# A change to a kernel

A Trainium2 kernel in Tile for eight cores. Each change is traced through the code before it is run; then its result is given, and at the end why.

## The inputs

From the reference program:

~~~python
kernel_name = 'mk_adaln_ffn_d1_seqx_r4_ca6032'
~~~

The reference program's inputs, by name, type and shape, before any split over the cores:

~~~text
x: bfloat16 [8, 512, 256]
cond_256: bfloat16 [8, 64]
L0_cond_q_right: bfloat16 [4, 64]
L0_cond_spectral_gate: bfloat16 [1, 1, 1, 64]
L0_ffn_W_in: bfloat16 [256, 256]
L0_ffn_b_in: bfloat16 [256]
L0_ffn_W_gate: bfloat16 [256, 8]
L0_ffn_b_gate: bfloat16 [8]
L0_ffn_W1: bfloat16 [8, 256, 1024]
L0_ffn_b1: bfloat16 [8, 1024]
L0_ffn_W2: bfloat16 [8, 1024, 256]
L0_ffn_b2: bfloat16 [8, 256]
L0_ffn_W_out: bfloat16 [256, 256]
L0_ffn_b_out: bfloat16 [256]
~~~

## The kernel

This version passes the check below.

~~~python
import concourse.bass as bass
import concourse.tile as tile
from concourse import mybir
BF = mybir.dt.bfloat16
F32 = mybir.dt.float32
ALU = mybir.AluOpType
ACT = mybir.ActivationFunctionType
AX = mybir.AxisListType
PSUM = bass.MemoryType.PSUM
def input_shard_spec():
    return {"x": (("core_a", "core_b", "hbm"), None, None)}
def kernel(tc, ins, outs):
    nc = tc.nc
    out = outs[0]
    ins = {k: v[:] for k, v in ins.items()}
    x = ins["x"]
    with (
        tc.sbuf_pool(name="const", bufs=1) as cp,
        tc.sbuf_pool(name="work", bufs=3) as wp,
        tc.psum_pool(name="ps", bufs=5) as pp,
        tc.psum_pool(name="acc", bufs=1) as pacc,
    ):
        condT = cp.tile([128, 8], BF, name="condT")
        qT = cp.tile([128, 4], BF, name="qT")
        gT = cp.tile([128, 1], BF, name="gT")
        with nc.allow_non_contiguous_dma("tiny transposed loads"):
            for h in range(2):
                s = slice(64 * h, 64 * h + 64)
                nc.scalar.dma_start(out=condT[s, :], in_=ins["cond_256"].rearrange("r d -> d r"))
                nc.scalar.dma_start(out=qT[s, :], in_=ins["L0_cond_q_right"].rearrange("r d -> d r"))
                nc.scalar.dma_start(out=gT[s, :], in_=ins["L0_cond_spectral_gate"].rearrange("a b c d -> d (a b c)"))
        x_sb = cp.tile([128, 4, 256], BF, name="x_sb")
        nc.sync.dma_start(out=x_sb[:], in_=x[0].rearrange("(i p) d -> p i d", p=128))
        win = cp.tile([128, 2, 256], BF, name="win")
        nc.sync.dma_start(out=win[:], in_=ins["L0_ffn_W_in"].rearrange("(k p) c -> p k c", p=128))
        wgate = cp.tile([128, 2, 8], BF, name="wgate")
        nc.sync.dma_start(out=wgate[:], in_=ins["L0_ffn_W_gate"].rearrange("(k p) c -> p k c", p=128))
        bin_ = cp.tile([128, 2], BF, name="bin_")
        with nc.allow_non_contiguous_dma("bias columns"):
            nc.sync.dma_start(out=bin_[:], in_=ins["L0_ffn_b_in"].rearrange("(k p) -> p k", p=128))
        bgate = cp.tile([1, 8], BF, name="bgate")
        nc.sync.dma_start(out=bgate[:], in_=ins["L0_ffn_b_gate"].unsqueeze(0))
        W1 = [cp.tile([128, 2, 1024], BF, name=f"w1_{e}") for e in range(8)]
        W2 = [cp.tile([128, 8, 256], BF, name=f"w2_{e}") for e in range(8)]
        b1 = cp.tile([128, 8, 8], BF, name="b1")
        b2 = cp.tile([8, 256], BF, name="b2")
        wout = cp.tile([128, 2, 256], BF, name="wout")
        bout = cp.tile([1, 256], BF, name="bout")
        with nc.allow_non_contiguous_dma("bias columns"):
            nc.gpsimd.dma_start(out=b1[:], in_=ins["L0_ffn_b1"].rearrange("e (t p) -> p e t", p=128))
        nc.gpsimd.dma_start(out=b2[:], in_=ins["L0_ffn_b2"])
        nc.gpsimd.dma_start(out=wout[:], in_=ins["L0_ffn_W_out"].rearrange("(k p) c -> p k c", p=128))
        nc.gpsimd.dma_start(out=bout[:], in_=ins["L0_ffn_b_out"].unsqueeze(0))
        for e in range(8):
            nc.sync.dma_start(out=W1[e][:], in_=ins["L0_ffn_W1"][e].rearrange("(k p) c -> p k c", p=128))
            nc.sync.dma_start(out=W2[e][:], in_=ins["L0_ffn_W2"][e].rearrange("(k p) c -> p k c", p=128))
        identf = cp.tile([128, 128], F32, name="identf")
        nc.gpsimd.memset(identf[:], 0.0)
        nc.gpsimd.affine_select(out=identf[:], in_=identf[:], pattern=[[-1, 128]], compare_op=ALU.not_equal, fill=1.0, base=0, channel_multiplier=1)
        ident = cp.tile([128, 128], BF, name="ident")
        nc.gpsimd.tensor_copy(ident[:], identf[:])
        identd = cp.tile([128, 64], F32, name="identd")
        nc.gpsimd.tensor_add(identd[:], identf[:, 0:64], identf[:, 64:128])
        ones = cp.tile([128, 128], BF, name="ones")
        nc.vector.memset(ones[:], 1.0)
        cf = cp.tile([128, 8], F32, name="cf")
        sq = cp.tile([128, 8], F32, name="sq")
        ss = cp.tile([128, 2], F32, name="ss")
        qf = cp.tile([128, 4], F32, name="qf")
        nc.vector.tensor_copy(cf[:], condT[:])
        nc.vector.tensor_copy(qf[:], qT[:])
        nc.vector.tensor_mul(sq[:], cf[:], cf[:])
        nc.vector.reduce_sum(ss[:, 0:1], sq[:], axis=AX.X)
        nc.vector.tensor_mul(sq[:, 0:4], qf[:], qf[:])
        nc.vector.reduce_sum(ss[:, 1:2], sq[:, 0:4], axis=AX.X)
        nc.vector.tensor_scalar_add(ss[:], ss[:], 1e-8)
        scl = cp.tile([128, 1], F32, name="scl")
        nc.vector.tensor_mul(scl[:], ss[:, 0:1], ss[:, 1:2])
        nc.scalar.sqrt(scl[:], scl[:])
        nc.vector.reciprocal(scl[:], scl[:])
        nc.vector.tensor_mul(scl[:], scl[:], gT[:])
        Lm = cp.tile([128, 16], F32, name="Lm")
        Rm = cp.tile([128, 16], F32, name="Rm")
        def put(eng, m, start, step, n, src, sign):
            dst = m[:, start : start + step * (n - 1) + 1 : step]
            eng.tensor_scalar_mul(dst, src.to_broadcast([128, n]) if n > 1 else src, float(sign))
        for (k, st, sp, n, sg) in [(0, 0, 5, 4, 1), (1, 4, 10, 2, 1), (1, 1, 10, 2, -1), (2, 7, 1, 2, 1), (2, 2, 11, 2, -1), (3, 9, 3, 2, 1), (3, 3, 3, 2, -1)]:
            put(nc.vector, Lm, st, sp, n, cf[:, k : k + 1], sg)
        for (k, st, sp, n, sg) in [(0, 0, 5, 4, 1), (1, 1, 13, 2, 1), (1, 4, 7, 2, -1), (2, 2, 5, 2, 1), (2, 8, 5, 2, -1), (3, 3, 6, 2, 1), (3, 6, 6, 2, -1)]:
            put(nc.vector, Rm, st, sp, n, qf[:, k : k + 1], sg)
        prod = cp.tile([128, 4, 4, 4], F32, name="prod")
        nc.vector.tensor_mul(
            prod[:],
            Lm[:].rearrange("p (i k) -> p i k", k=4).unsqueeze(2).to_broadcast([128, 4, 4, 4]),
            Rm[:].rearrange("p (k j) -> p j k", k=4).unsqueeze(1).to_broadcast([128, 4, 4, 4]),
        )
        A = cp.tile([128, 4, 4], F32, name="A")
        nc.vector.reduce_sum(A[:], prod[:], axis=AX.X)
        AA = cp.tile([128, 2, 4], F32, name="AA")
        nc.vector.tensor_scalar_mul(AA[0:64], A[0:64, 0:4:2, :], scl[0:64])
        nc.vector.tensor_scalar_mul(AA[64:128], A[64:128, 1:4:2, :], scl[64:128])
        T = cp.tile([128, 8, 64], F32, name="T")
        nc.vector.tensor_mul(
            T[:],
            identd[:].unsqueeze(1).to_broadcast([128, 8, 64]),
            AA[:].rearrange("p a b -> p (a b)").unsqueeze(2).to_broadcast([128, 8, 64]),
        )
        Tb = cp.tile([128, 8, 64], BF, name="Tb")
        nc.vector.tensor_copy(Tb[:], T[:])
        Tv = T[:].rearrange("p (k j) d -> p k (j d)", k=2)
        Tbv = Tb[:].rearrange("p (k j) d -> p k (j d)", k=2)
        xT = cp.tile([128, 2, 512], BF, name="xT")
        for k in range(2):
            pt = pp.tile([128, 512], BF, name="ps")
            for i in range(4):
                nc.tensor.transpose(pt[:, 128 * i : 128 * i + 128], x_sb[:, i, 128 * k : 128 * k + 128], ident[:])
            nc.scalar.copy(xT[:, k, :], pt[:])
        winT = cp.tile([128, 2, 256], BF, name="winT")
        pt = pp.tile([128, 512], BF, name="ps")
        for c in range(2):
            for k in range(2):
                nc.tensor.transpose(pt[:, 256 * c + 128 * k : 256 * c + 128 * k + 128], win[:, k, 128 * c : 128 * c + 128], ident[:])
        nc.scalar.copy(winT[:].rearrange("p a b -> p (a b)"), pt[:])
        pg = pp.tile([128, 2, 8], F32, name="ps")
        for k in range(2):
            for c in range(2):
                nc.tensor.matmul(pg[:, k, :], lhsT=winT[:, c, 128 * k : 128 * k + 128], rhs=wgate[:, c, :], start=(c == 0), stop=(c == 1))
        wg1 = cp.tile([128, 2, 8], F32, name="wg1")
        nc.scalar.copy(wg1[:], pg[:])
        pl = pp.tile([128, 2, 8], F32, name="ps")
        for j in range(2):
            for k in range(2):
                nc.tensor.matmul(pl[:, j, :], lhsT=Tv[:, k, 128 * j : 128 * j + 128], rhs=wg1[:, k, :], start=(k == 0), stop=(k == 1))
        wl_hi = cp.tile([128, 2, 8], BF, name="wl_hi")
        wl_lo = cp.tile([128, 2, 8], BF, name="wl_lo")
        nc.vector.tensor_copy(wl_hi[:], pl[:])
        nc.vector.tensor_sub(wl_lo[:], pl[:], wl_hi[:])
        pw = pp.tile([128, 2, 256], F32, name="ps")
        for j in range(2):
            for k in range(2):
                nc.tensor.matmul(pw[:, j, :], lhsT=Tbv[:, k, 128 * j : 128 * j + 128], rhs=win[:, k, :], start=(k == 0), stop=(k == 1))
        weff = cp.tile([128, 2, 256], BF, name="weff")
        nc.scalar.copy(weff[:], pw[:])
        binb = cp.tile([128, 2, 128], BF, name="binb")
        nc.gpsimd.tensor_copy(binb[:], bin_[:].unsqueeze(2).to_broadcast([128, 2, 128]))
        lg = pp.tile([128, 4, 8], F32, name="ps")
        for i in range(4):
            ti = slice(128 * i, 128 * i + 128)
            nc.tensor.matmul(lg[:, i, :], lhsT=ones[0:1, :], rhs=bgate[:], start=True, stop=False)
            for k in range(2):
                nc.tensor.matmul(lg[:, i, :], lhsT=binb[:, k, :], rhs=wgate[:, k, :], start=False, stop=False)
                nc.tensor.matmul(lg[:, i, :], lhsT=xT[:, k, ti], rhs=wl_hi[:, k, :], start=False, stop=False)
                nc.tensor.matmul(lg[:, i, :], lhsT=xT[:, k, ti], rhs=wl_lo[:, k, :], start=False, stop=(k == 1))
        tT = cp.tile([128, 2, 512], BF, name="tT")
        binf = cp.tile([128, 2], F32, name="binf")
        nc.vector.tensor_copy(binf[:], bin_[:])
        b1f = cp.tile([128, 8, 8], F32, name="b1f")
        nc.vector.tensor_copy(b1f[:], b1[:])
        for c in range(2):
            ph = pp.tile([128, 512], F32, name="ps")
            for k in range(2):
                nc.tensor.matmul(ph[:], lhsT=weff[:, k, 128 * c : 128 * c + 128], rhs=xT[:, k, :], start=(k == 0), stop=(k == 1))
            nc.scalar.activation(tT[:, c, :], ph[:], ACT.Identity, bias=binf[:, c : c + 1])
        lgs = cp.tile([128, 4, 8], F32, name="lgs")
        nc.vector.tensor_copy(lgs[:], lg[:])
        srt = cp.tile([128, 4, 8], F32, name="srt")
        for i in range(4):
            nc.vector.max(out=srt[:, i, :], in_=lgs[:, i, :])
        dl = cp.tile([128, 4, 8], F32, name="dl")
        nc.vector.tensor_sub(dl[:], lgs[:], srt[:, :, 0:1].to_broadcast([128, 4, 8]))
        ex = cp.tile([128, 4, 8], F32, name="ex")
        nc.scalar.activation(ex[:], dl[:], ACT.Exp)
        mask = cp.tile([128, 4, 8], F32, name="mask")
        nc.vector.tensor_tensor(mask[:], lgs[:], srt[:, :, 1:2].to_broadcast([128, 4, 8]), op=ALU.is_ge)
        nc.vector.tensor_mul(ex[:], ex[:], mask[:])
        den = cp.tile([128, 4], F32, name="den")
        nc.vector.reduce_sum(den[:], ex[:], axis=AX.X)
        nc.vector.reciprocal(den[:], den[:])
        route = cp.tile([128, 4, 8], BF, name="route")
        nc.vector.tensor_mul(route[:], ex[:], den[:].unsqueeze(2).to_broadcast([128, 4, 8]))
        pr = pp.tile([8, 512], BF, name="ps")
        for i in range(4):
            nc.tensor.transpose(pr[:, 128 * i : 128 * i + 128], route[:, i, :], ident[:])
        rT = cp.tile([8, 512], BF, name="rT")
        nc.vector.tensor_copy(rT[:], pr[:])
        moe = [pacc.tile([128, 512], F32, name=f"moe{c}") for c in range(2)]
        for c in range(2):
            nc.tensor.matmul(moe[c][:], lhsT=b2[:, 128 * c : 128 * c + 128], rhs=rT[:], start=True, stop=False)
        for e in range(8):
            pb = pp.tile([128, 512], F32, name="ps")
            rb = wp.tile([128, 4, 128], BF, name="rb")
            nc.gpsimd.tensor_copy(rb[:], route[:, :, e : e + 1].to_broadcast([128, 4, 128]))
            for i in range(4):
                nc.tensor.matmul(pb[:, 128 * i : 128 * i + 128], lhsT=rb[:, i, :], rhs=ident[:], start=True, stop=True)
            rbc = wp.tile([128, 512], BF, name="rbc")
            nc.vector.tensor_copy(rbc[:], pb[:])
            mids = []
            for t in range(8):
                pm = pp.tile([128, 512], F32, name="ps")
                for k in range(2):
                    nc.tensor.matmul(pm[:], lhsT=W1[e][:, k, 128 * t : 128 * t + 128], rhs=tT[:, k, :], start=(k == 0), stop=(k == 1))
                ma = wp.tile([128, 512], BF, name="ma")
                nc.scalar.activation(ma[:], pm[:], ACT.Relu, bias=b1f[:, e, t : t + 1])
                mid = wp.tile([128, 512], BF, name=f"mid", bufs=10)
                nc.vector.tensor_mul(mid[:], ma[:], rbc[:])
                mids.append(mid)
            for t in range(8):
                for c in range(2):
                    nc.tensor.matmul(moe[c][:], lhsT=W2[e][:, t, 128 * c : 128 * c + 128], rhs=mids[t][:], start=False, stop=(e == 7 and t == 7))
        moeT = cp.tile([128, 2, 512], BF, name="moeT")
        nc.scalar.copy(moeT[:, 0, :], moe[0][:])
        nc.vector.tensor_copy(moeT[:, 1, :], moe[1][:])
        y = cp.tile([128, 4, 256], BF, name="y")
        for i in range(4):
            po = pp.tile([128, 256], F32, name="ps")
            nc.tensor.matmul(po[:], lhsT=ones[0:1, :], rhs=bout[:], start=True, stop=False)
            for c in range(2):
                nc.tensor.matmul(po[:], lhsT=moeT[:, c, 128 * i : 128 * i + 128], rhs=wout[:, c, :], start=False, stop=(c == 1))
            nc.vector.tensor_add(y[:, i, :], po[:], x_sb[:, i, :])
        every = cp.tile([128, 8, 4, 256], BF, name="every")
        with tc.collective(replica_groups=[list(range(8))], shared_outs=[every[:]], sems=1) as cc:
            (recv,) = cc.sems
            inc = cc.remote_dma_broadcast_einops(
                every[:].rearrange("p r i d -> p r (i d)"), y[:].rearrange("p i d -> p (i d)"), remote_sem=recv, repeat="R p f -> S p R f"
            )
            cc.wait_inc(recv, inc, acquire=[every[:]])
        for r in range(8):
            nc.sync.dma_start(out=out[r].rearrange("(i p) d -> p i d", p=128), in_=every[:, r])
~~~

## The check

Each version is built for the chip and then run in the instruction-level simulator with its race detector on. The run must end, and the outputs must be finite and agree with the reference within bounds. A version can fail by a data race, a semaphore race, a deadlock, NaN or inf, wrong values, a read of memory that it has not written, or a refusal by the build. The simulator fills memory that was never written with NaN and refuses most reads of bytes that still belong to an earlier tile. Tile gives a tile its slot at its first write; tiles of one tag take their slots in the order in which the code first writes them, while other ready work may be reordered; a deadlock over slots is found when the kernel is built.

## Change 1, to the kernel above

~~~diff
--- before.py
+++ after.py
@@ -2,11 +2,18 @@
 import concourse.tile as tile
 from concourse import mybir
 BF = mybir.dt.bfloat16
+F16 = mybir.dt.float16
 F32 = mybir.dt.float32
+I32 = mybir.dt.int32
+U32 = mybir.dt.uint32
 ALU = mybir.AluOpType
 ACT = mybir.ActivationFunctionType
 AX = mybir.AxisListType
-PSUM = bass.MemoryType.PSUM
+BLK = 64
+NB = 23
+NBP = NB + 1
+NSLOT = NBP * BLK
+NG = NSLOT // 128
 def input_shard_spec():
     return {"x": (("core_a", "core_b", "hbm"), None, None)}
 def kernel(tc, ins, outs):
@@ -14,209 +21,386 @@
     out = outs[0]
     ins = {k: v[:] for k, v in ins.items()}
     x = ins["x"]
+    V, S, G, PE = nc.vector, nc.scalar, nc.gpsimd, nc.tensor
     with (
         tc.sbuf_pool(name="const", bufs=1) as cp,
         tc.sbuf_pool(name="work", bufs=3) as wp,
-        tc.psum_pool(name="ps", bufs=5) as pp,
-        tc.psum_pool(name="acc", bufs=1) as pacc,
+        tc.tile_pool(name="dram", bufs=1, space=bass.MemoryType.DRAM) as dp,
     ):
-        condT = cp.tile([128, 8], BF, name="condT")
-        qT = cp.tile([128, 4], BF, name="qT")
-        gT = cp.tile([128, 1], BF, name="gT")
+        cq = cp.tile([128, 13], BF, name="cq")
         with nc.allow_non_contiguous_dma("tiny transposed loads"):
             for h in range(2):
                 s = slice(64 * h, 64 * h + 64)
-                nc.scalar.dma_start(out=condT[s, :], in_=ins["cond_256"].rearrange("r d -> d r"))
-                nc.scalar.dma_start(out=qT[s, :], in_=ins["L0_cond_q_right"].rearrange("r d -> d r"))
-                nc.scalar.dma_start(out=gT[s, :], in_=ins["L0_cond_spectral_gate"].rearrange("a b c d -> d (a b c)"))
+                eng = nc.scalar if h else nc.sync
+                eng.dma_start(out=cq[s, 0:8], in_=ins["cond_256"].rearrange("r d -> d r"))
+                eng.dma_start(out=cq[s, 8:12], in_=ins["L0_cond_q_right"].rearrange("r d -> d r"))
+                eng.dma_start(out=cq[s, 12:13], in_=ins["L0_cond_spectral_gate"].rearrange("a b c d -> d (a b c)"))
         x_sb = cp.tile([128, 4, 256], BF, name="x_sb")
         nc.sync.dma_start(out=x_sb[:], in_=x[0].rearrange("(i p) d -> p i d", p=128))
         win = cp.tile([128, 2, 256], BF, name="win")
-        nc.sync.dma_start(out=win[:], in_=ins["L0_ffn_W_in"].rearrange("(k p) c -> p k c", p=128))
+        nc.scalar.dma_start(out=win[:], in_=ins["L0_ffn_W_in"].rearrange("(k p) c -> p k c", p=128))
         wgate = cp.tile([128, 2, 8], BF, name="wgate")
         nc.sync.dma_start(out=wgate[:], in_=ins["L0_ffn_W_gate"].rearrange("(k p) c -> p k c", p=128))
-        bin_ = cp.tile([128, 2], BF, name="bin_")
-        with nc.allow_non_contiguous_dma("bias columns"):
-            nc.sync.dma_start(out=bin_[:], in_=ins["L0_ffn_b_in"].rearrange("(k p) -> p k", p=128))
-        bgate = cp.tile([1, 8], BF, name="bgate")
-        nc.sync.dma_start(out=bgate[:], in_=ins["L0_ffn_b_gate"].unsqueeze(0))
+        rows = cp.tile([1, 264], BF, name="rows")
+        nc.scalar.dma_start(out=rows[:, 0:256], in_=ins["L0_ffn_b_in"].unsqueeze(0))
+        nc.sync.dma_start(out=rows[:, 256:264], in_=ins["L0_ffn_b_gate"].unsqueeze(0))
+        b1 = cp.tile([8, 1024], BF, name="b1")
+        b2 = cp.tile([8, 256], BF, name="b2")
+        wout = cp.tile([128, 2, 256], BF, name="wout")
+        boutb = cp.tile([128, 256], BF, name="boutb")
+        nc.scalar.dma_start(out=b1[:], in_=ins["L0_ffn_b1"])
+        nc.scalar.dma_start(out=b2[:], in_=ins["L0_ffn_b2"])
+        nc.scalar.dma_start(out=wout[:], in_=ins["L0_ffn_W_out"].rearrange("(k p) c -> p k c", p=128))
+        nc.scalar.dma_start(out=boutb[:], in_=ins["L0_ffn_b_out"].unsqueeze(0).to_broadcast([128, 256]))
         W1 = [cp.tile([128, 2, 1024], BF, name=f"w1_{e}") for e in range(8)]
         W2 = [cp.tile([128, 8, 256], BF, name=f"w2_{e}") for e in range(8)]
-        b1 = cp.tile([128, 8, 8], BF, name="b1")
-        b2 = cp.tile([8, 256], BF, name="b2")
-        wout = cp.tile([128, 2, 256], BF, name="wout")
-        bout = cp.tile([1, 256], BF, name="bout")
-        with nc.allow_non_contiguous_dma("bias columns"):
-            nc.gpsimd.dma_start(out=b1[:], in_=ins["L0_ffn_b1"].rearrange("e (t p) -> p e t", p=128))
-        nc.gpsimd.dma_start(out=b2[:], in_=ins["L0_ffn_b2"])
-        nc.gpsimd.dma_start(out=wout[:], in_=ins["L0_ffn_W_out"].rearrange("(k p) c -> p k c", p=128))
-        nc.gpsimd.dma_start(out=bout[:], in_=ins["L0_ffn_b_out"].unsqueeze(0))
-        for e in range(8):
-            nc.sync.dma_start(out=W1[e][:], in_=ins["L0_ffn_W1"][e].rearrange("(k p) c -> p k c", p=128))
-            nc.sync.dma_start(out=W2[e][:], in_=ins["L0_ffn_W2"][e].rearrange("(k p) c -> p k c", p=128))
         identf = cp.tile([128, 128], F32, name="identf")
-        nc.gpsimd.memset(identf[:], 0.0)
-        nc.gpsimd.affine_select(out=identf[:], in_=identf[:], pattern=[[-1, 128]], compare_op=ALU.not_equal, fill=1.0, base=0, channel_multiplier=1)
+        G.memset(identf[:], 0.0)
+        G.affine_select(out=identf[:], in_=identf[:], pattern=[[-1, 128]], compare_op=ALU.not_equal, fill=1.0, base=0, channel_multiplier=1)
         ident = cp.tile([128, 128], BF, name="ident")
-        nc.gpsimd.tensor_copy(ident[:], identf[:])
+        V.tensor_copy(ident[:], identf[:])
         identd = cp.tile([128, 64], F32, name="identd")
-        nc.gpsimd.tensor_add(identd[:], identf[:, 0:64], identf[:, 64:128])
+        V.tensor_add(identd[:], identf[:, 0:64], identf[:, 64:128])
         ones = cp.tile([128, 128], BF, name="ones")
-        nc.vector.memset(ones[:], 1.0)
-        cf = cp.tile([128, 8], F32, name="cf")
-        sq = cp.tile([128, 8], F32, name="sq")
-        ss = cp.tile([128, 2], F32, name="ss")
-        qf = cp.tile([128, 4], F32, name="qf")
-        nc.vector.tensor_copy(cf[:], condT[:])
-        nc.vector.tensor_copy(qf[:], qT[:])
-        nc.vector.tensor_mul(sq[:], cf[:], cf[:])
-        nc.vector.reduce_sum(ss[:, 0:1], sq[:], axis=AX.X)
-        nc.vector.tensor_mul(sq[:, 0:4], qf[:], qf[:])
-        nc.vector.reduce_sum(ss[:, 1:2], sq[:, 0:4], axis=AX.X)
-        nc.vector.tensor_scalar_add(ss[:], ss[:], 1e-8)
-        scl = cp.tile([128, 1], F32, name="scl")
-        nc.vector.tensor_mul(scl[:], ss[:, 0:1], ss[:, 1:2])
-        nc.scalar.sqrt(scl[:], scl[:])
-        nc.vector.reciprocal(scl[:], scl[:])
-        nc.vector.tensor_mul(scl[:], scl[:], gT[:])
-        Lm = cp.tile([128, 16], F32, name="Lm")
-        Rm = cp.tile([128, 16], F32, name="Rm")
-        def put(eng, m, start, step, n, src, sign):
-            dst = m[:, start : start + step * (n - 1) + 1 : step]
-            eng.tensor_scalar_mul(dst, src.to_broadcast([128, n]) if n > 1 else src, float(sign))
-        for (k, st, sp, n, sg) in [(0, 0, 5, 4, 1), (1, 4, 10, 2, 1), (1, 1, 10, 2, -1), (2, 7, 1, 2, 1), (2, 2, 11, 2, -1), (3, 9, 3, 2, 1), (3, 3, 3, 2, -1)]:
-            put(nc.vector, Lm, st, sp, n, cf[:, k : k + 1], sg)
-        for (k, st, sp, n, sg) in [(0, 0, 5, 4, 1), (1, 1, 13, 2, 1), (1, 4, 7, 2, -1), (2, 2, 5, 2, 1), (2, 8, 5, 2, -1), (3, 3, 6, 2, 1), (3, 6, 6, 2, -1)]:
-            put(nc.vector, Rm, st, sp, n, qf[:, k : k + 1], sg)
-        prod = cp.tile([128, 4, 4, 4], F32, name="prod")
-        nc.vector.tensor_mul(
-            prod[:],
-            Lm[:].rearrange("p (i k) -> p i k", k=4).unsqueeze(2).to_broadcast([128, 4, 4, 4]),
-            Rm[:].rearrange("p (k j) -> p j k", k=4).unsqueeze(1).to_broadcast([128, 4, 4, 4]),
-        )
-        A = cp.tile([128, 4, 4], F32, name="A")
-        nc.vector.reduce_sum(A[:], prod[:], axis=AX.X)
-        AA = cp.tile([128, 2, 4], F32, name="AA")
-        nc.vector.tensor_scalar_mul(AA[0:64], A[0:64, 0:4:2, :], scl[0:64])
-        nc.vector.tensor_scalar_mul(AA[64:128], A[64:128, 1:4:2, :], scl[64:128])
-        T = cp.tile([128, 8, 64], F32, name="T")
-        nc.vector.tensor_mul(
-            T[:],
-            identd[:].unsqueeze(1).to_broadcast([128, 8, 64]),
-            AA[:].rearrange("p a b -> p (a b)").unsqueeze(2).to_broadcast([128, 8, 64]),
-        )
-        Tb = cp.tile([128, 8, 64], BF, name="Tb")
-        nc.vector.tensor_copy(Tb[:], T[:])
-        Tv = T[:].rearrange("p (k j) d -> p k (j d)", k=2)
-        Tbv = Tb[:].rearrange("p (k j) d -> p k (j d)", k=2)
-        xT = cp.tile([128, 2, 512], BF, name="xT")
+        V.memset(ones[:], 1.0)
+        tri = cp.tile([128, 128], BF, name="tri")
+        G.affine_select(out=tri[:], in_=ones[:], pattern=[[1, 128]], compare_op=ALU.is_gt, fill=0.0, base=0, channel_multiplier=-1)
+        trii = cp.tile([8, 8], BF, name="trii")
+        G.affine_select(out=trii[:], in_=ones[0:8, 0:8], pattern=[[1, 8]], compare_op=ALU.is_ge, fill=0.0, base=0, channel_multiplier=-1)
+        tri64 = cp.tile([8, 8], BF, name="tri64")
+        V.tensor_scalar_mul(tri64[:], tri[0:8, 0:8], float(BLK))
+        thr = cp.tile([8, 7], F32, name="thr")
+        G.iota(thr[:], pattern=[[BLK, 7]], base=BLK, channel_multiplier=0, allow_small_or_imprecise_dtypes=True)
+        iob = cp.tile([8, NB], F32, name="iob")
+        G.iota(iob[:], pattern=[[1, NB]], base=0, channel_multiplier=0, allow_small_or_imprecise_dtypes=True)
+        cap = cp.tile([1, 8], F32, name="cap")
+        G.iota(cap[:], pattern=[[1, 8]], base=16, channel_multiplier=0, allow_small_or_imprecise_dtypes=True)
+        ios = cp.tile([128, NBP, BLK], F16, name="ios")
+        G.iota(ios[:].rearrange("p a b -> p (a b)"), pattern=[[1, NSLOT]], base=1, channel_multiplier=0, allow_small_or_imprecise_dtypes=True)
+        iot = cp.tile([128, 512], F16, name="iot")
+        G.iota(iot[:], pattern=[[1, 512]], base=0, channel_multiplier=0, allow_small_or_imprecise_dtypes=True)
+        thb = cp.tile([128, NBP], F32, name="thb")
+        G.iota(thb[:], pattern=[[BLK, NBP]], base=BLK, channel_multiplier=0, allow_small_or_imprecise_dtypes=True)
+        tw = cp.tile([128, 4, 2, 2], F32, name="tw")
         for k in range(2):
-            pt = pp.tile([128, 512], BF, name="ps")
-            for i in range(4):
-                nc.tensor.transpose(pt[:, 128 * i : 128 * i + 128], x_sb[:, i, 128 * k : 128 * k + 128], ident[:])
-            nc.scalar.copy(xT[:, k, :], pt[:])
-        winT = cp.tile([128, 2, 256], BF, name="winT")
-        pt = pp.tile([128, 512], BF, name="ps")
-        for c in range(2):
+            G.iota(tw[:, :, k, 0], pattern=[[128, 4]], base=0, channel_multiplier=1, allow_small_or_imprecise_dtypes=True)
+        ztab = cp.tile([128, NG * 2], F32, name="ztab")
+        G.memset(ztab[:], 0.0)
+        table = dp.tile([NSLOT, 2], F32, name="table")
+        G.dma_start(out=table[:].rearrange("(g p) c -> p g c", p=128), in_=ztab[:].rearrange("p (g c) -> p g c", c=2))
+        with tc.psum_pool(name="ps", bufs=1) as pp:
+            def ps(shape, dt, tag):
+                return pp.tile(shape, dt, name=tag, tag=tag)
+            cf = cp.tile([128, 13], F32, name="cf")
+            V.tensor_copy(cf[:], cq[:])
+            sq = cp.tile([128, 12], F32, name="sq")
+            ss = cp.tile([128, 2], F32, name="ss")
+            V.tensor_mul(sq[:], cf[:, 0:12], cf[:, 0:12])
+            V.reduce_sum(ss[:, 0:1], sq[:, 0:8], axis=AX.X)
+            V.reduce_sum(ss[:, 1:2], sq[:, 8:12], axis=AX.X)
+            V.tensor_scalar_add(ss[:], ss[:], 1e-8)
+            scl = cp.tile([128, 1], F32, name="scl")
+            V.tensor_mul(scl[:], ss[:, 0:1], ss[:, 1:2])
+            S.sqrt(scl[:], scl[:])
+            V.reciprocal(scl[:], scl[:])
+            V.tensor_mul(scl[:], scl[:], cf[:, 12:13])
+            Lm = cp.tile([128, 16], F32, name="Lm")
+            Rm = cp.tile([128, 16], F32, name="Rm")
+            def put(m, start, step, n, src, sign):
+                dst = m[:, start : start + step * (n - 1) + 1 : step]
+                V.tensor_scalar_mul(dst, src.to_broadcast([128, n]), float(sign))
+            for (k, st, sp, n, sg) in [(0, 0, 5, 4, 1), (1, 4, 10, 2, 1), (1, 1, 10, 2, -1), (2, 7, 1, 2, 1), (2, 2, 11, 2, -1), (3, 9, 3, 2, 1), (3, 3, 3, 2, -1)]:
+                put(Lm, st, sp, n, cf[:, k : k + 1], sg)
+            for (k, st, sp, n, sg) in [(0, 0, 5, 4, 1), (1, 1, 13, 2, 1), (1, 4, 7, 2, -1), (2, 2, 5, 2, 1), (2, 8, 5, 2, -1), (3, 3, 6, 2, 1), (3, 6, 6, 2, -1)]:
+                put(Rm, st, sp, n, cf[:, 8 + k : 9 + k], sg)
+            prod = cp.tile([128, 4, 4, 4], F32, name="prod")
+            V.tensor_mul(
+                prod[:],
+                Lm[:].rearrange("p (i k) -> p i k", k=4).unsqueeze(2).to_broadcast([128, 4, 4, 4]),
+                Rm[:].rearrange("p (k j) -> p j k", k=4).unsqueeze(1).to_broadcast([128, 4, 4, 4]),
+            )
+            A = cp.tile([128, 4, 4], F32, name="A")
+            V.reduce_sum(A[:], prod[:], axis=AX.X)
+            AA = cp.tile([128, 2, 4], F32, name="AA")
+            V.tensor_scalar_mul(AA[0:64], A[0:64, 0:4:2, :], scl[0:64])
+            V.tensor_scalar_mul(AA[64:128], A[64:128, 1:4:2, :], scl[64:128])
+            T = cp.tile([128, 8, 64], F32, name="T")
+            V.tensor_mul(
+                T[:],
+                identd[:].unsqueeze(1).to_broadcast([128, 8, 64]),
+                AA[:].rearrange("p a b -> p (a b)").unsqueeze(2).to_broadcast([128, 8, 64]),
+            )
+            Tb = cp.tile([128, 8, 64], BF, name="Tb")
+            S.copy(Tb[:], T[:])
+            Tv = T[:].rearrange("p (k j) d -> p k (j d)", k=2)
+            Tbv = Tb[:].rearrange("p (k j) d -> p k (j d)", k=2)
+            xT = cp.tile([128, 2, 512], BF, name="xT")
             for k in range(2):
-                nc.tensor.transpose(pt[:, 256 * c + 128 * k : 256 * c + 128 * k + 128], win[:, k, 128 * c : 128 * c + 128], ident[:])
-        nc.scalar.copy(winT[:].rearrange("p a b -> p (a b)"), pt[:])
-        pg = pp.tile([128, 2, 8], F32, name="ps")
-        for k in range(2):
+                pt = ps([128, 512], BF, f"a{k}")
+                for i in range(4):
+                    PE.transpose(pt[:, 128 * i : 128 * i + 128], x_sb[:, i, 128 * k : 128 * k + 128], ident[:])
+                S.copy(xT[:, k, :], pt[:])
+            winT = cp.tile([128, 2, 256], BF, name="winT")
+            pt = ps([128, 512], BF, "b0")
             for c in range(2):
-                nc.tensor.matmul(pg[:, k, :], lhsT=winT[:, c, 128 * k : 128 * k + 128], rhs=wgate[:, c, :], start=(c == 0), stop=(c == 1))
-        wg1 = cp.tile([128, 2, 8], F32, name="wg1")
-        nc.scalar.copy(wg1[:], pg[:])
-        pl = pp.tile([128, 2, 8], F32, name="ps")
-        for j in range(2):
+                for k in range(2):
+                    PE.transpose(pt[:, 256 * c + 128 * k : 256 * c + 128 * k + 128], win[:, k, 128 * c : 128 * c + 128], ident[:])
+            S.copy(winT[:].rearrange("p a b -> p (a b)"), pt[:])
+            pbi = ps([128, 2, 128], F32, "b1")
+            for c in range(2):
+                PE.matmul(pbi[:, c, :], lhsT=rows[:, 128 * c : 128 * c + 128], rhs=ones[0:1, :], start=True, stop=True)
+            binb = cp.tile([128, 2, 128], BF, name="binb")
+            S.copy(binb[:], pbi[:])
+            plb = ps([128, 8], F32, "b0")
+            PE.matmul(plb[:], lhsT=ones[0:1, :], rhs=rows[:, 256:264], start=True, stop=False)
+            for c in range(2):
+                PE.matmul(plb[:], lhsT=binb[:, c, :], rhs=wgate[:, c, :], start=False, stop=(c == 1))
+            lbias = cp.tile([128, 8], F32, name="lbias")
+            S.copy(lbias[:], plb[:])
+            pg = ps([128, 2, 8], F32, "b1")
             for k in range(2):
-                nc.tensor.matmul(pl[:, j, :], lhsT=Tv[:, k, 128 * j : 128 * j + 128], rhs=wg1[:, k, :], start=(k == 0), stop=(k == 1))
-        wl_hi = cp.tile([128, 2, 8], BF, name="wl_hi")
-        wl_lo = cp.tile([128, 2, 8], BF, name="wl_lo")
-        nc.vector.tensor_copy(wl_hi[:], pl[:])
-        nc.vector.tensor_sub(wl_lo[:], pl[:], wl_hi[:])
-        pw = pp.tile([128, 2, 256], F32, name="ps")
-        for j in range(2):
-            for k in range(2):
-                nc.tensor.matmul(pw[:, j, :], lhsT=Tbv[:, k, 128 * j : 128 * j + 128], rhs=win[:, k, :], start=(k == 0), stop=(k == 1))
-        weff = cp.tile([128, 2, 256], BF, name="weff")
-        nc.scalar.copy(weff[:], pw[:])
-        binb = cp.tile([128, 2, 128], BF, name="binb")
-        nc.gpsimd.tensor_copy(binb[:], bin_[:].unsqueeze(2).to_broadcast([128, 2, 128]))
-        lg = pp.tile([128, 4, 8], F32, name="ps")
-        for i in range(4):
-            ti = slice(128 * i, 128 * i + 128)
-            nc.tensor.matmul(lg[:, i, :], lhsT=ones[0:1, :], rhs=bgate[:], start=True, stop=False)
-            for k in range(2):
-                nc.tensor.matmul(lg[:, i, :], lhsT=binb[:, k, :], rhs=wgate[:, k, :], start=False, stop=False)
-                nc.tensor.matmul(lg[:, i, :], lhsT=xT[:, k, ti], rhs=wl_hi[:, k, :], start=False, stop=False)
-                nc.tensor.matmul(lg[:, i, :], lhsT=xT[:, k, ti], rhs=wl_lo[:, k, :], start=False, stop=(k == 1))
-        tT = cp.tile([128, 2, 512], BF, name="tT")
-        binf = cp.tile([128, 2], F32, name="binf")
-        nc.vector.tensor_copy(binf[:], bin_[:])
-        b1f = cp.tile([128, 8, 8], F32, name="b1f")
-        nc.vector.tensor_copy(b1f[:], b1[:])
-        for c in range(2):
-            ph = pp.tile([128, 512], F32, name="ps")
-            for k in range(2):
-                nc.tensor.matmul(ph[:], lhsT=weff[:, k, 128 * c : 128 * c + 128], rhs=xT[:, k, :], start=(k == 0), stop=(k == 1))
-            nc.scalar.activation(tT[:, c, :], ph[:], ACT.Identity, bias=binf[:, c : c + 1])
-        lgs = cp.tile([128, 4, 8], F32, name="lgs")
-        nc.vector.tensor_copy(lgs[:], lg[:])
-        srt = cp.tile([128, 4, 8], F32, name="srt")
-        for i in range(4):
-            nc.vector.max(out=srt[:, i, :], in_=lgs[:, i, :])
-        dl = cp.tile([128, 4, 8], F32, name="dl")
-        nc.vector.tensor_sub(dl[:], lgs[:], srt[:, :, 0:1].to_broadcast([128, 4, 8]))
-        ex = cp.tile([128, 4, 8], F32, name="ex")
-        nc.scalar.activation(ex[:], dl[:], ACT.Exp)
-        mask = cp.tile([128, 4, 8], F32, name="mask")
-        nc.vector.tensor_tensor(mask[:], lgs[:], srt[:, :, 1:2].to_broadcast([128, 4, 8]), op=ALU.is_ge)
-        nc.vector.tensor_mul(ex[:], ex[:], mask[:])
-        den = cp.tile([128, 4], F32, name="den")
-        nc.vector.reduce_sum(den[:], ex[:], axis=AX.X)
-        nc.vector.reciprocal(den[:], den[:])
-        route = cp.tile([128, 4, 8], BF, name="route")
-        nc.vector.tensor_mul(route[:], ex[:], den[:].unsqueeze(2).to_broadcast([128, 4, 8]))
-        pr = pp.tile([8, 512], BF, name="ps")
-        for i in range(4):
-            nc.tensor.transpose(pr[:, 128 * i : 128 * i + 128], route[:, i, :], ident[:])
-        rT = cp.tile([8, 512], BF, name="rT")
-        nc.vector.tensor_copy(rT[:], pr[:])
-        moe = [pacc.tile([128, 512], F32, name=f"moe{c}") for c in range(2)]
-        for c in range(2):
-            nc.tensor.matmul(moe[c][:], lhsT=b2[:, 128 * c : 128 * c + 128], rhs=rT[:], start=True, stop=False)
-        for e in range(8):
-            pb = pp.tile([128, 512], F32, name="ps")
-            rb = wp.tile([128, 4, 128], BF, name="rb")
-            nc.gpsimd.tensor_copy(rb[:], route[:, :, e : e + 1].to_broadcast([128, 4, 128]))
-            for i in range(4):
-                nc.tensor.matmul(pb[:, 128 * i : 128 * i + 128], lhsT=rb[:, i, :], rhs=ident[:], start=True, stop=True)
-            rbc = wp.tile([128, 512], BF, name="rbc")
-            nc.vector.tensor_copy(rbc[:], pb[:])
-            mids = []
+                for c in range(2):
+                    PE.matmul(pg[:, k, :], lhsT=winT[:, c, 128 * k : 128 * k + 128], rhs=wgate[:, c, :], start=(c == 0), stop=(c == 1))
+            wg1 = cp.tile([128, 2, 8], F32, name="wg1")
+            S.copy(wg1[:], pg[:])
+            pl = ps([128, 2, 8], F32, "c0")
+            for j in range(2):
+                for k in range(2):
+                    PE.matmul(pl[:, j, :], lhsT=Tv[:, k, 128 * j : 128 * j + 128], rhs=wg1[:, k, :], start=(k == 0), stop=(k == 1))
+            wl = cp.tile([128, 2, 2, 8], BF, name="wl")
+            V.tensor_copy(wl[:, 0], pl[:])
+            V.tensor_sub(wl[:, 1], pl[:], wl[:, 0])
+            lg = ps([128, 4, 8], F32, "c1")
+            for i in range(4):
+                for k in range(2):
+                    for q in range(2):
+                        PE.matmul(lg[:, i, :], lhsT=xT[:, k, 128 * i : 128 * i + 128], rhs=wl[:, q, k, :], start=(k == 0 and q == 0), stop=(k == 1 and q == 1))
+            pw = ps([128, 2, 256], F32, "c0")
+            for j in range(2):
+                for k in range(2):
+                    PE.matmul(pw[:, j, :], lhsT=Tbv[:, k, 128 * j : 128 * j + 128], rhs=win[:, k, :], start=(k == 0), stop=(k == 1))
+            weff = cp.tile([128, 2, 256], BF, name="weff")
+            S.copy(weff[:], pw[:])
+            t_sb = cp.tile([128, 4, 256], BF, name="t_sb")
+            for hf in range(2):
+                pt2 = ps([128, 2, 256], F32, f"a{hf}")
+                for ii in range(2):
+                    i = 2 * hf + ii
+                    PE.matmul(pt2[:, ii, :], lhsT=ones[0:1, :], rhs=rows[:, 0:256], start=True, stop=False)
+                    for k in range(2):
+                        PE.matmul(pt2[:, ii, :], lhsT=xT[:, k, 128 * i : 128 * i + 128], rhs=weff[:, k, :], start=False, stop=(k == 1))
+                S.copy(t_sb[:, 2 * hf : 2 * hf + 2, :], pt2[:])
+            lgs = cp.tile([128, 4, 8], F32, name="lgs")
+            V.tensor_add(lgs[:], lg[:], lbias[:].unsqueeze(1).to_broadcast([128, 4, 8]))
+            srt = cp.tile([128, 4, 8], F32, name="srt")
+            for i in range(4):
+                V.max(out=srt[:, i, :], in_=lgs[:, i, :])
+            mask = cp.tile([128, 4, 8], BF, name="mask")
+            V.tensor_tensor(mask[:], lgs[:], srt[:, :, 1:2].to_broadcast([128, 4, 8]), op=ALU.is_ge)
+            pc = ps([8, NB], F32, "b0")
+            for i in range(4):
+                PE.matmul(pc[:], lhsT=mask[:, i, :], rhs=ones[:, 0:NB], start=(i == 0), stop=(i == 3))
+            sl_ps = ps([128, 4, 8], F32, "b1")
+            PE.matmul(sl_ps[:], lhsT=tri[:], rhs=mask[:], start=True, stop=False)
+            for j in range(3):
+                PE.matmul(sl_ps[:, j + 1 : 4, :], lhsT=ones[:], rhs=mask[:, j : j + 1, :].to_broadcast([128, 3 - j, 8]), start=False, stop=False)
+            junk = cp.tile([8, 7], F32, name="junk")
+            nbf = cp.tile([8, 1], F32, name="nbf")
+            cnt = cp.tile([8, 1], F32, name="cnt")
+            V.tensor_copy(cnt[:], pc[:, 0:1])
+            V.tensor_scalar(out=junk[:], in0=thr[:], scalar1=cnt[:], scalar2=1.0, op0=ALU.is_lt, op1=ALU.add, accum_out=nbf[:])
+            nbb = cp.tile([8, 128], BF, name="nbb")
+            V.tensor_copy(nbb[:], nbf[:].to_broadcast([8, 128]))
+            PE.matmul(sl_ps[:], lhsT=nbb[:], rhs=tri64[:].unsqueeze(1).to_broadcast([8, 4, 8]), start=False, stop=True)
+            pend = ps([1, 8], F32, "c0")
+            PE.matmul(pend[:], lhsT=nbb[:, 0:1], rhs=trii[:], start=True, stop=True)
+            ends = cp.tile([1, 8], I32, name="ends")
+            V.tensor_tensor(ends[:], pend[:], cap[:], op=ALU.min)
+            sl = cp.tile([128, 4, 8], F32, name="sl")
+            V.scalar_tensor_tensor(out=sl[:], in0=sl_ps[:], scalar=1.0, in1=mask[:], op0=ALU.add, op1=ALU.mult)
+            s12 = cp.tile([128, 4, 2], F32, name="s12")
+            ssum = cp.tile([128, 4], F32, name="ssum")
+            V.reduce_max(s12[:, :, 0], sl[:], axis=AX.X)
+            V.reduce_sum(ssum[:], sl[:], axis=AX.X)
+            V.tensor_sub(s12[:, :, 1], ssum[:], s12[:, :, 0])
+            dsl = cp.tile([128, 4], F32, name="dsl")
+            V.tensor_sub(dsl[:], s12[:, :, 0], s12[:, :, 1])
+            shp = [128, NBP, 4]
+            selc = cp.tile(shp, F32, name="selc")
+            sel = cp.tile(shp, F16, name="sel")
+            V.tensor_tensor(selc[:], s12[:, :, 0].unsqueeze(1).to_broadcast(shp), thb[:].unsqueeze(2).to_broadcast(shp), op=ALU.is_le)
+            V.tensor_mul(selc[:], selc[:], dsl[:].unsqueeze(1).to_broadcast(shp))
+            V.tensor_add(sel[:], selc[:], s12[:, :, 1].unsqueeze(1).to_broadcast(shp))
+            pe_ = ps([8, NB], F32, "c1")
+            PE.matmul(pe_[:], lhsT=trii[:], rhs=nbb[:, 0:NB], start=True, stop=True)
+            base = cp.tile([8, 2], F32, name="base")
+            V.tensor_copy(base[:, 1:2], pe_[:, 0:1])
+            V.tensor_sub(base[:, 0:1], base[:, 1:2], nbf[:])
+            ge = cp.tile([8, NB], F32, name="ge")
+            oh = cp.tile([8, NB], BF, name="oh")
+            V.tensor_scalar(out=ge[:], in0=iob[:], scalar1=base[:, 0:1], scalar2=None, op0=ALU.is_ge)
+            V.scalar_tensor_tensor(out=oh[:], in0=iob[:], scalar=base[:, 1:2], in1=ge[:], op0=ALU.is_lt, op1=ALU.mult)
+            pb = ps([128, 10, NB], F32, "a0")
             for t in range(8):
-                pm = pp.tile([128, 512], F32, name="ps")
-                for k in range(2):
-                    nc.tensor.matmul(pm[:], lhsT=W1[e][:, k, 128 * t : 128 * t + 128], rhs=tT[:, k, :], start=(k == 0), stop=(k == 1))
-                ma = wp.tile([128, 512], BF, name="ma")
-                nc.scalar.activation(ma[:], pm[:], ACT.Relu, bias=b1f[:, e, t : t + 1])
-                mid = wp.tile([128, 512], BF, name=f"mid", bufs=10)
-                nc.vector.tensor_mul(mid[:], ma[:], rbc[:])
-                mids.append(mid)
-            for t in range(8):
-                for c in range(2):
-                    nc.tensor.matmul(moe[c][:], lhsT=W2[e][:, t, 128 * c : 128 * c + 128], rhs=mids[t][:], start=False, stop=(e == 7 and t == 7))
-        moeT = cp.tile([128, 2, 512], BF, name="moeT")
-        nc.scalar.copy(moeT[:, 0, :], moe[0][:])
-        nc.vector.tensor_copy(moeT[:, 1, :], moe[1][:])
+                PE.matmul(pb[:, t, :], lhsT=b1[:, 128 * t : 128 * t + 128], rhs=oh[:], start=True, stop=True)
+            for c in range(2):
+                PE.matmul(pb[:, 8 + c, :], lhsT=b2[:, 128 * c : 128 * c + 128], rhs=oh[:], start=True, stop=True)
+            bblk = cp.tile([128, 10, NB], F32, name="bblk")
+            S.copy(bblk[:], pb[:])
+            dl = cp.tile([128, 4, 8], F32, name="dl")
+            G.tensor_sub(dl[:], lgs[:], srt[:, :, 0:1].to_broadcast([128, 4, 8]))
+            ex = cp.tile([128, 4, 8], F32, name="ex")
+            S.activation(ex[:], dl[:], ACT.Exp)
+            G.tensor_mul(ex[:], ex[:], mask[:])
+            den = cp.tile([128, 4], F32, name="den")
+            V.reduce_sum(den[:], ex[:], axis=AX.X)
+            V.reciprocal(den[:], den[:])
+            w1e = cp.tile([128, 4, 8], F32, name="w1e")
+            V.tensor_tensor(w1e[:], sl[:], s12[:, :, 0:1].to_broadcast([128, 4, 8]), op=ALU.is_equal)
+            V.tensor_mul(w1e[:], w1e[:], ex[:])
+            wm = cp.tile([128, 4], F32, name="wm")
+            V.reduce_sum(wm[:], w1e[:], axis=AX.X)
+            V.tensor_mul(tw[:, :, 0, 1], wm[:], den[:])
+            V.tensor_scalar(out=tw[:, :, 1, 1], in0=tw[:, :, 0, 1], scalar1=-1.0, scalar2=1.0, op0=ALU.mult, op1=ALU.add)
+            si = [cp.tile([128, 1], U32, name=f"si{q}") for q in range(8)]
+            for i in range(4):
+                for k in range(2):
+                    V.tensor_scalar_add(si[2 * i + k][:], s12[:, i, k : k + 1], -1.0)
+            for i in range(4):
+                for k in range(2):
+                    G.indirect_dma_start(
+                        out=table[:], out_offset=bass.IndirectOffsetOnAxis(ap=si[2 * i + k][:], axis=0),
+                        in_=tw[:, i, k, :], in_offset=None,
+                    )
+            tokw = cp.tile([128, NG, 2], F32, name="tokw")
+            nc.sync.dma_start(out=tokw[:], in_=table[:].rearrange("(g p) c -> p g c", p=128))
+            xb = cp.tile([128, 4, 256], F32, name="xb")
+            G.tensor_add(xb[:], x_sb[:], boutb[:].unsqueeze(1).to_broadcast([128, 4, 256]))
+        sall = cp.tile([128, NBP, 4, BLK], BF, name="sall")
+        xs = cp.tile([128, 2, BLK], BF, name="xs")
+        mids = [cp.tile([128, 2, BLK], BF, name=f"mid{c}") for c in range(4)]
+        eo = cp.tile([128, 2, NSLOT], BF, name="eo")
+        Pm = [cp.tile([128, 512], BF, name=f"P{g}") for g in range(NG)]
+        V.memset(eo[:, :, NB * BLK :], 0.0)
+        names = ["sW%d" % e for e in range(8)] + ["sS", "sX", "sM0", "sM1", "sM2", "sM3", "pM", "pX", "pE", "sE", "sP"]
+        sem = {n: tc.alloc_semaphore(n) for n in names}
+        with tc.psum_pool(name="ffn", bufs=1) as fp:
+            pm = [fp.tile([128, 2, BLK], F32, name=f"pm{c}") for c in range(4)]
+            px = fp.tile([128, 2, BLK], F32, name="px")
+            pe2 = fp.tile([128, 2, 512], F32, name="pe2")
+            done = {
+                (sem["sE"], NB): [eo],
+                (sem["sP"], NG): [*Pm],
+                (sem["sX"], 0): [],
+            }
+            done = {(sem["sE"], NB): [eo, xs, *mids, *pm, px, pe2, sall], (sem["sP"], NG): Pm}
+            for e in range(8):
+                done[(sem[f"sW{e}"], 32)] = [W1[e], W2[e]]
+            for n, v in (("pM", 4 * NB), ("pX", NBP), ("pE", NB)):
+                done[(sem[n], v)] = []
+            with tc.tile_critical(name="ffn", done=done):
+                for e in range(8):
+                    nc.sync.dma_start(out=W1[e][:], in_=ins["L0_ffn_W1"][e].rearrange("(k p) c -> p k c", p=128)).then_inc(sem[f"sW{e}"], 16)
+                    nc.sync.dma_start(out=W2[e][:], in_=ins["L0_ffn_W2"][e].rearrange("(k p) c -> p k c", p=128)).then_inc(sem[f"sW{e}"], 16)
+                def make_S(b):
+                    V.tensor_tensor(
+                        sall[:, b], ios[:, b : b + 1, :].to_broadcast([128, 4, BLK]),
+                        sel[:, b, :].unsqueeze(2).to_broadcast([128, 4, BLK]), op=ALU.is_equal,
+                    ).then_inc(sem["sS"], 1)
+                def make_P(g):
+                    V.tensor_scalar(
+                        out=Pm[g][:], in0=iot[:], scalar1=tokw[:, g, 0:1], scalar2=tokw[:, g, 1:2],
+                        op0=ALU.is_equal, op1=ALU.mult,
+                    ).then_inc(sem["sP"], 1)
+                for b in range(3):
+                    make_S(b)
+                for b in range(NB):
+                    for c in (1, 3):
+                        V.wait_ge(sem["pM"], 4 * b + c + 1)
+                        for q in range(2):
+                            ii = V.tensor_scalar(
+                                out=mids[c][:, q, :], in0=pm[c][:, q, :], scalar1=bblk[:, 2 * c + q, b : b + 1], scalar2=0.0,
+                                op0=ALU.add, op1=ALU.max,
+                            )
+                        ii.then_inc(sem[f"sM{c}"], 1)
+                    if b + 3 < NBP:
+                        make_S(b + 3)
+                    if 10 <= b < 10 + NG:
+                        make_P(b - 10)
+                def evac_x(b):
+                    S.wait_ge(sem["pX"], b + 1)
+                    S.copy(xs[:], px[:]).then_inc(sem["sX"], 1)
+                def evac_e(b):
+                    S.wait_ge(sem["pE"], b + 1)
+                    for h in range(2):
+                        ii = S.activation(eo[:, h, BLK * b : BLK * b + BLK], pe2[:, h, 0:BLK], ACT.Identity, bias=bblk[:, 8 + h, b : b + 1])
+                    ii.then_inc(sem["sE"], 1)
+                evac_x(0)
+                for b in range(NB):
+                    if b:
+                        evac_e(b - 1)
+                    for c in (0, 2):
+                        S.wait_ge(sem["pM"], 4 * b + c + 1)
+                        for q in range(2):
+                            ii = S.activation(mids[c][:, q, :], pm[c][:, q, :], ACT.Relu, bias=bblk[:, 2 * c + q, b : b + 1])
+                        ii.then_inc(sem[f"sM{c}"], 1)
+                    evac_x(b + 1)
+                evac_e(NB - 1)
+                def dispatch(sv):
+                    first = True
+                    for h in range(2):
+                        for i in range(4):
+                            mm = PE.matmul(px[:, h, :], lhsT=t_sb[:, i, 128 * h : 128 * h + 128], rhs=sv(i), start=(i == 0), stop=(i == 3))
+                            if first:
+                                mm._wait_ge(sem["sS"], 1)
+                                mm.then_inc(sem["sS"], -1)
+                                first = False
+                    mm.then_inc(sem["pX"], 1)
+                regs = [PE.value_load(ends[0:1, e : e + 1], min_val=1, max_val=NB) for e in range(7)]
+                dispatch(lambda i: sall[:, 0, i, :])
+                for e in range(8):
+                    lo = 0 if e == 0 else regs[e - 1]
+                    hi = NB if e == 7 else regs[e]
+                    PE.wait_ge(sem[f"sW{e}"], 32)
+                    with PE.Fori(lo, hi) as b:
+                        for c in range(4):
+                            for q in range(2):
+                                t = 2 * c + q
+                                for k in range(2):
+                                    mm = PE.matmul(pm[c][:, q, :], lhsT=W1[e][:, k, 128 * t : 128 * t + 128], rhs=xs[:, k, :], start=(k == 0), stop=(k == 1))
+                                    if t == 0 and k == 0:
+                                        mm._wait_ge(sem["sX"], 1)
+                                        mm.then_inc(sem["sX"], -1)
+                            mm.then_inc(sem["pM"], 1)
+                        sf = sall[:].rearrange("p b i s -> p (b i s)")
+                        dispatch(lambda i: sf[:, bass.ds(b * 256 + (256 + 64 * i), 64)])
+                        for c in range(4):
+                            for q in range(2):
+                                t = 2 * c + q
+                                for h in range(2):
+                                    mm = PE.matmul(pe2[:, h, 0:BLK], lhsT=W2[e][:, t, 128 * h : 128 * h + 128], rhs=mids[c][:, q, :], start=(t == 0), stop=(t == 7))
+                                    if q == 0 and h == 0:
+                                        mm._wait_ge(sem[f"sM{c}"], 1)
+                                        mm.then_inc(sem[f"sM{c}"], -1)
+                        mm.then_inc(sem["pE"], 1)
+                PE.wait_ge(sem["sX"], 1)
+                PE.sem_inc(sem["sX"], -1)
         y = cp.tile([128, 4, 256], BF, name="y")
-        for i in range(4):
-            po = pp.tile([128, 256], F32, name="ps")
-            nc.tensor.matmul(po[:], lhsT=ones[0:1, :], rhs=bout[:], start=True, stop=False)
-            for c in range(2):
-                nc.tensor.matmul(po[:], lhsT=moeT[:, c, 128 * i : 128 * i + 128], rhs=wout[:, c, :], start=False, stop=(c == 1))
-            nc.vector.tensor_add(y[:, i, :], po[:], x_sb[:, i, :])
+        ys = [cp.tile([128, 256], BF, name=f"y{g}") for g in range(NG)]
+        with tc.psum_pool(name="post", bufs=2) as op:
+            for g in range(NG):
+                py = op.tile([128, 256], F32, name="py")
+                for h in range(2):
+                    PE.matmul(py[:], lhsT=eo[:, h, 128 * g : 128 * g + 128], rhs=wout[:, h, :], start=(h == 0), stop=(h == 1))
+                if g % 2:
+                    V.tensor_copy(ys[g][:], py[:])
+                else:
+                    S.copy(ys[g][:], py[:])
+            for i in range(4):
+                po = op.tile([128, 256], F32, name="po")
+                for g in range(NG):
+                    PE.matmul(po[:], lhsT=Pm[g][:, 128 * i : 128 * i + 128], rhs=ys[g][:], start=(g == 0), stop=(g == NG - 1))
+                V.tensor_add(y[:, i, :], po[:], xb[:, i, :])
         every = cp.tile([128, 8, 4, 256], BF, name="every")
         with tc.collective(replica_groups=[list(range(8))], shared_outs=[every[:]], sems=1) as cc:
             (recv,) = cc.sems
~~~

### Trace

1. The diff, hunk by hunk.
   - Constants: `BLK=64`, `NB=23`, `NBP=24`, `NSLOT=1536`, `NG=12`. The new dtypes F16, I32 and U32 appear.
   - Loads: `cq` replaces three tiles, and `rows`, `b1` [8,1024] and `boutb` are new. The W1/W2 loads move into a critical section.
   - Index constants: `tri`, `trii`, `tri64`, `thr`, `iob`, `cap`, `ios`, `iot`, `thb`, `tw`, and the DRAM tile `table`.
   - PSUM pool `ps`: six tags a0, a1, b0, b1, c0, c1, with bufs=1.
   - Routing: `mask`, `sl`, `s12`, `sel`, `oh`, `bblk`, eight scatters into `table`, and the read-back `tokw`.
   - The critical `ffn`: semaphores sW0–7, sS, sX, sM0–3, pM, pX, pE, sE, sP; PSUM `pm[4]`, `px`, `pe2`; and a register-bounded loop on PE.
   - Tail: `ys`, pool `post`, `y`.

2. Tag order in `ps`. b0 carries pt, plb, pc; b1 carries pbi, pg, sl_ps; c0 carries pl, pw, pend; c1 carries lg, pe_; a0 and a1 carry pt, then pt2, and a0 also pb. Does any tile wait on a later tile of its own tag? `pg` needs `winT` and the release of pbi by `S.copy(binb[:], pbi[:])`, both earlier. `sl_ps` stays open until `nbb`, which needs `pc` in b0; `pc` needs plb released by the `lbias` copy. `pend` follows pw's copy to `weff`. No cycle. Six banks are used.

3. Slot arithmetic. `tri[p,c]` is 1 for p<c, so the first matmul counts earlier tokens of the same tile. The three `ones` matmuls add tiles j to tiles j+1..3. The last adds 64 times the blocks of earlier experts. `start=True` covers all of `sl_ps[:]`, and the later partial writes accumulate. `sl` is then 1-based and 0 where unmasked.

4. Block counts. `thr` is 64..448, so `thr < cnt` is true ceil(cnt/64)-1 times for a nonempty expert. `op1=ALU.add, scalar2=1.0, accum_out=nbf[:]` gives the wanted count if the 1.0 seeds the sum. If it were added per element, nbf would be 7 too large. The call's use of one accumulator with op1 as the reduction suggests the seed reading, but the printed lines do not settle it. With the seed, 1024 pairs over 8 experts need at most 16+7=23 blocks, an empty expert included. The cap `16+e` equals 23-(7-e), so it never cuts a legal value, and every loop runs at least once.

5. `sel`. For block b, if the larger slot is ≤ 64(b+1), the larger is chosen, otherwise the smaller. A token's two slots lie in different experts, hence different blocks, so at most one matches `ios[:, b]`. F16 holds integers to 1536 exactly. At b=0 with slots 10 and 700, 700 ≤ 64 fails, so 10 is chosen and matches. At b=10 (641..704), 700 ≤ 704 selects 700. Correct.

6. Table. `si` is slot-1, between 0 and 1471, inside 1536 rows. Are indices repeated within one scatter? The DMA page of the Trainium skill warns about that; slots are unique per token and expert, and each scatter uses one `i,k`. Unused rows are zero from `ztab`. Ordering between zero fill, scatters and `tokw` is through the tracked DRAM tile. Zero rows give token 0 with weight 0, so `Pm` rows are zero.

7. Ranges of `oh`. `pe_` holds inclusive cumulative ends and `base` start and end, so a block beyond the total has zero bias. Its `sall` columns match nothing, so its xs is 0 and its output finite. `eo` beyond column 1472 is memset; columns 0..1471 come from 23 `evac_e` calls. No unwritten read.

8. PSUM in `ffn`: pm takes 4 banks, px 1, pe2 [128,2,512] F32 2 banks; 7 of 8. The h=0 and h=1 groups of pe2 interleave over t. The PSUM page says a start clears a whole bank's bits; the halves are in separate banks, so neither loses its partial sum. The pm and px groups sharing a bank run one after another.

9. Counts. `make_S` runs 3+21=24 times; dispatch 1+23=24. sX: `evac_x` 24 times, decremented in 23 blocks plus the last `PE.sem_inc(sem["sX"], -1)`. sM: 23 each. pM ends at 92, pX at 24, pE and sE at 23. `make_P` runs for b=10..21, 12 times. sW reaches 32 from two DMAs, and the wait takes the full sum. All `done` values are met.

10. First block. PE dispatches 0 (sS 1), pX=1; ACT copies xs, sX=1. PE waits sX, decrements, writes pm0..3. Dispatch 1 writes px: was px still being read? sX was met by the copy that read it. pX=2 lets ACT overwrite xs; were pm matmuls still reading it? The tensor page states that matmuls complete in program order, and pX comes after them. PE then waits sM0..3 before each use of mids.

11. Middle block, b=10. pm0 is rewritten after block 9's sM waits, so its readers are done. mids[1] is rewritten after pM ≥ 42, which follows block 9's pe2 matmuls. pe2 restarts at t=0 only after sM0; ACT runs `evac_e(b - 1)` before its c=0 work, and its queue is strict FIFO, so the earlier read is finished. The dispatch slice starts at 10*256+256=2816, block 11.

12. Last block, b=22: slice end 22*256+256+192+64=6144, the exact size of sall. ACT does evac_x(23), then evac_e(22). Releasing px, xs, pm and sall on sE=23 is sound: ACT's px read precedes it, VectorE's pm reads precede pE through sM3.

13. Semaphore races by decrement. sX and sM alternate 0 and 1: a new increment needs pX or pM, posted after the decrementing matmul. sS may stand at 3 while PE decrements and VectorE adds more. Can a wait pass for the wrong block? All increments come from VectorE in block order and all decrements from PE in order, so ≥1 before the n-th decrement means n blocks written. That closes by count; how the detector treats signed updates cannot be read from the code.

14. Operands. GpSimd touches only SBUF and DRAM: `dl`, `ex`, `xb` read SBUF tiles. Instructions with PSUM read one tensor from it (`wl[:,1]` uses pl and SBUF). The guarded operands xs, sall and mids are all `rhs`, so a weight load pulled ahead reads only resident t_sb or W tiles behind the sW wait.

15. Tail. `ys[g]` rows are slots, `Pm[g]` maps slots to tokens, `xb` adds x and b_out; weights w and 1-w sum to one, and b2 is added per expert before its slot's weight, as in the reference. `post` has 2 tags times 2 bufs, four banks.

16. Weighing. No failure was found. The riskiest new access is PE's dynamic read of `sall` while VectorE fills later blocks, closed by `mm._wait_ge(sem["sS"], 1)` with in-order increments. Left open are the accumulator seed (wrong values or a bad index if read otherwise) and the detector's view of decrements. The forecast is a pass.

Verdict before the run: it passes the check (chance of passing: 72 in 100).

### Result

The version failed with a semaphore race.

~~~text
concourse.bass_interp.WorkerRaceCondition: Worker process crashed during simulation: 1 (exit code 1), 2 (exit code 1), 3 (exit code 1), 4 (exit code 1), 5 (exit code 1), 6 (exit code 1), 7 (exit code 1), 8 (exit code 1)
Worker 1 raised bass_rust.SemaphoreRace: PE (I-2160) waits for semaphore $111 sM0 >= 1 but is not ordered after PE (I-1012) (decremented it to 0), which can make it false again: on hardware the wait may pass before that, after it, or never.
(The other workers' errors are in this exception's `raised`, and on stderr.)
~~~

## Trying a fix

Worker 1 reports PE's I-2160, a wait for sM0 >= 1, not ordered after PE's I-1012, an earlier decrement to 0; the other workers' errors are left out. `mm.then_inc(sem[f"sM{c}"], -1)` acts when its matmul completes. The next block's wait could therefore still see the old 1. Before it, PE waits only for sS and sX, and `evac_x(b + 1)` raises sX before `evac_e(b)` waits for pE, so neither wait implies that block b's second-layer matmuls ended. Step 13 ordered the new increment after the decrement, but not the wait. sM1 to sM3 share the gap; sX is closed through sM0, sS through pX and sX. A repair must place pE before the sX that opens the next block. ACT's order can do that without another semaphore.

~~~diff
--- before.py
+++ after.py
@@ -338,6 +338,4 @@
                 evac_x(0)
                 for b in range(NB):
-                    if b:
-                        evac_e(b - 1)
                     for c in (0, 2):
                         S.wait_ge(sem["pM"], 4 * b + c + 1)
@@ -345,4 +343,6 @@
                             ii = S.activation(mids[c][:, q, :], pm[c][:, q, :], ACT.Relu, bias=bblk[:, 2 * c + q, b : b + 1])
                         ii.then_inc(sem[f"sM{c}"], 1)
+                    if b + 1 < NB:
+                        evac_e(b)
                     evac_x(b + 1)
                 evac_e(NB - 1)
~~~

PE's sX wait for block b+1 now follows pE >= b+1, hence all four sM decrements of block b. No deadlock arises, since PE waits for that sX only after issuing block b's second layer. The last block keeps `evac_x(NB)` before `evac_e(NB - 1)`, so sE = 23 still covers the final read of px; the counts stay 24 and 23. The accumulator seed and a race hidden behind this one remain the main risks. Chance of passing: 77 in 100.

The patched version passed the check.

The pass confirms that pE before sX orders the sM waits; it was not run on a chip. The patch cures the fault for the check and keeps the decrements, giving up the overlap of `S.copy(xs[:], px[:])` with the second layer. "PE waits only for sS and sX" omits `PE.wait_ge(sem[f"sW{e}"], 32)` and earlier sM waits. "A repair must" is too strong: any other order that puts each sM wait after the last decrement would serve. The last-block exception was not tested alone.

## Why change 1 failed

By the message's rule, a wait must be ordered after every earlier decrement that can make it false again; for a decrement attached to a matmul, as here, a place on the PE queue does not count as that order. The Trainium skill's PSUM page says that matmuls complete in program order and that an attached update fires on completion. Before the change, the kernel had no hand-written semaphores in its expert loop, and Tile supplied the waits.

On a chip. Only the checker objects to this; by the code and the pages no harm to the result on a chip follows (not run).

The trace in hindsight. Step 13 met the place and closed it too early. It wrote "That closes by count; how the detector treats signed updates cannot be read from the code", and step 16 listed the same point as open yet forecast a pass. Step 13's order of each new increment after the decrement holds, but the next wait needed its own order. For sX and sS the printed waits already gave one, and the patched version passes with their decrements in place; for sM they did not. Step 11 rests on the sM waits without asking this. Step 4 has a slip that plays no part in the failure: with the 1.0 added to each of the seven elements, `nbf` would be the number of true comparisons plus 7 where plus 1 is wanted, so 6 too large and not 7.

Step 9 is right that "All `done` values are met", for the totals listed. Step 12's release on sE = 23 relied on `evac_x(23)` coming before `evac_e(22)`, and the patched version keeps that order for the last block. `ios`, `sel`, `bblk`, `ends`, `t_sb`, `iot` and `tokw` stand in no `done` list; the patched version passes without them there.

To carry over. When a manual critical section consumes a semaphore with `then_inc(sem, -1)` on a matmul and waits again for the same value, expect a semaphore race even where the counts balance, unless another wait or an explicit drain orders each new wait after the last decrement. Trace that chain for each semaphore, or check whether the waits could be rising thresholds instead, which in a loop with register bounds such as `PE.Fori(lo, hi)` cannot be one fixed number.
